# Engine queue waits on the SP, DVE and Pool queues, and matmul order in the transposed score step

A Trainium2 kernel in raw Bass, reviewed for correctness before it was run.

## The reference

~~~python
import numpy as np
import jax
import jax.numpy as jnp
def _softmax(x, axis=-1):
    return jax.nn.softmax(x, axis=axis)
def _gelu(x):
    return jax.nn.gelu(x, approximate=True)
def _silu(x):
    return jax.nn.silu(x)
def _sigmoid(x):
    return jax.nn.sigmoid(x)
def _layernorm(x, axis=-1, eps=1e-05):
    m = jnp.mean(x, axis=axis, keepdims=True)
    v = jnp.var(x, axis=axis, keepdims=True)
    return (x - m) / jnp.sqrt(v + eps)
def _scatter_add(tgt, idx, src, axis=0):
    return tgt.at[idx].add(src)
def _segment_sum(src, seg, n):
    return jax.ops.segment_sum(src, seg, n)
kernel_name = 'mk_seq_postln_d1_jaxref_r8_642313'
def setup_inputs(seed: int=0):
    np.random.seed(seed)
    _w = jnp.asarray
    def _L0_attn_setup():
        import jax, jax.numpy as jnp
        import numpy as np
        D_MODEL = 128
        NUM_HEADS = 16
        HEAD_DIM = D_MODEL // NUM_HEADS
        ALPHA = 1.0
        key = jax.random.key(seed)
        ks = jax.random.split(key, 9)
        B, T, D = (2, 256, D_MODEL)
        s = 1.0 / np.sqrt(D)
        inp = {'x': jax.random.normal(ks[0], (B, T, D), dtype=jnp.float32), 'Wq': jax.random.uniform(ks[1], (D, D), jnp.float32, -s, s), 'bq': jax.random.uniform(ks[2], (D,), jnp.float32, -s, s), 'Wk': jax.random.uniform(ks[3], (D, D), jnp.float32, -s, s), 'bk': jax.random.uniform(ks[4], (D,), jnp.float32, -s, s), 'Wv': jax.random.uniform(ks[5], (D, D), jnp.float32, -s, s), 'bv': jax.random.uniform(ks[6], (D,), jnp.float32, -s, s), 'Wo': jax.random.uniform(ks[7], (D, D), jnp.float32, -s, s), 'bo': jax.random.uniform(ks[8], (D,), jnp.float32, -s, s)}
        return inp
    _L0_attn_in = _L0_attn_setup()
    def _L0_ffn_setup():
        import jax, jax.numpy as jnp
        import numpy as np
        D_IN, D_HID = (128, 512)
        def _ternary(key, shape):
            return jax.random.randint(key, shape, -1, 2).astype(jnp.float32)
        def _tlin(x, w, s):
            return jnp.einsum('bsi,oi->bso', x, w) * s
        key = jax.random.key(seed)
        ks = jax.random.split(key, 12)
        inv = lambda fan: 1.0 / np.sqrt(fan).astype(np.float32)
        return {'x': jax.random.normal(ks[0], (4, 256, D_IN), dtype=jnp.float32), 'w1_w': _ternary(ks[1], (D_HID, D_IN)), 'w1_s': jax.random.uniform(ks[2], (D_HID,), dtype=jnp.float32) * inv(D_IN), 'w2_w': _ternary(ks[3], (D_HID, D_IN)), 'w2_s': jax.random.uniform(ks[4], (D_HID,), dtype=jnp.float32) * inv(D_IN), 'h1_w': _ternary(ks[5], (D_HID, D_HID)), 'h1_s': jax.random.uniform(ks[6], (D_HID,), dtype=jnp.float32) * inv(D_HID), 'h2_w': _ternary(ks[7], (D_HID, D_HID)), 'h2_s': jax.random.uniform(ks[8], (D_HID,), dtype=jnp.float32) * inv(D_HID), 'w3_w': _ternary(ks[9], (D_IN, D_HID)), 'w3_s': jax.random.uniform(ks[10], (D_IN,), dtype=jnp.float32) * inv(D_HID)}
    _L0_ffn_in = _L0_ffn_setup()
    _d = {'L0_attn_x': _L0_attn_in['x'], 'L0_attn_Wq': _L0_attn_in['Wq'], 'L0_attn_bq': _L0_attn_in['bq'], 'L0_attn_Wk': _L0_attn_in['Wk'], 'L0_attn_bk': _L0_attn_in['bk'], 'L0_attn_Wv': _L0_attn_in['Wv'], 'L0_attn_bv': _L0_attn_in['bv'], 'L0_attn_Wo': _L0_attn_in['Wo'], 'L0_attn_bo': _L0_attn_in['bo'], 'L0_ffn_w1_w': _L0_ffn_in['w1_w'], 'L0_ffn_w1_s': _L0_ffn_in['w1_s'], 'L0_ffn_w2_w': _L0_ffn_in['w2_w'], 'L0_ffn_w2_s': _L0_ffn_in['w2_s'], 'L0_ffn_h1_w': _L0_ffn_in['h1_w'], 'L0_ffn_h1_s': _L0_ffn_in['h1_s'], 'L0_ffn_h2_w': _L0_ffn_in['h2_w'], 'L0_ffn_h2_s': _L0_ffn_in['h2_s'], 'L0_ffn_w3_w': _L0_ffn_in['w3_w'], 'L0_ffn_w3_s': _L0_ffn_in['w3_s']}
    _x0 = _d['L0_attn_x']
    _d['L0_attn_x'] = jax.random.normal(jax.random.fold_in(jax.random.key(seed), 1), (32, 256, 128), dtype=_x0.dtype)
    del _x0
    return _d
def reference(L0_attn_x, L0_attn_Wq, L0_attn_bq, L0_attn_Wk, L0_attn_bk, L0_attn_Wv, L0_attn_bv, L0_attn_Wo, L0_attn_bo, L0_ffn_w1_w, L0_ffn_w1_s, L0_ffn_w2_w, L0_ffn_w2_s, L0_ffn_h1_w, L0_ffn_h1_s, L0_ffn_h2_w, L0_ffn_h2_s, L0_ffn_w3_w, L0_ffn_w3_s):
    def _L0_attn_ref(x, Wq, bq, Wk, bk, Wv, bv, Wo, bo):
        import jax, jax.numpy as jnp
        import numpy as np
        D_MODEL = 128
        NUM_HEADS = 16
        HEAD_DIM = D_MODEL // NUM_HEADS
        ALPHA = 1.0
        B, T, D = x.shape
        H, hd = (NUM_HEADS, HEAD_DIM)
        def split_heads(y):
            return y.reshape(B, T, H, hd).transpose(0, 2, 1, 3)
        Q = split_heads(x @ Wq.T + bq)
        K = split_heads(x @ Wk.T + bk)
        V = split_heads(x @ Wv.T + bv)
        scores = jnp.einsum('bhid,bhjd->bhij', Q, K) / jnp.sqrt(jnp.float32(hd))
        t = jnp.arange(T)
        delta = t[:, None] - t[None, :]
        causal_mask = delta < 0
        decay = jnp.where(causal_mask, 0.0, -delta.astype(jnp.float32) ** ALPHA)
        scores = jnp.where(causal_mask, -jnp.inf, scores) + decay
        attn = jax.nn.softmax(scores, axis=-1)
        out = jnp.einsum('bhij,bhjd->bhid', attn, V)
        out = out.transpose(0, 2, 1, 3).reshape(B, T, D)
        return out @ Wo.T + bo
    def _L0_ffn_ref(x, w1_w, w1_s, w2_w, w2_s, h1_w, h1_s, h2_w, h2_s, w3_w, w3_s):
        import jax, jax.numpy as jnp
        import numpy as np
        D_IN, D_HID = (128, 512)
        def _ternary(key, shape):
            return jax.random.randint(key, shape, -1, 2).astype(jnp.float32)
        def _tlin(x, w, s):
            return jnp.einsum('bsi,oi->bso', x, w) * s
        h = jax.nn.silu(_tlin(x, w1_w, w1_s)) * _tlin(x, w2_w, w2_s)
        h = jax.nn.gelu(_tlin(h, h1_w, h1_s), approximate=False)
        h = jax.nn.gelu(_tlin(h, h2_w, h2_s), approximate=False)
        return _tlin(h, w3_w, w3_s)
    x = L0_attn_x
    x = _layernorm(x + _L0_attn_ref(x, L0_attn_Wq, L0_attn_bq, L0_attn_Wk, L0_attn_bk, L0_attn_Wv, L0_attn_bv, L0_attn_Wo, L0_attn_bo), axis=-1)
    x = _layernorm(x + _L0_ffn_ref(x, L0_ffn_w1_w, L0_ffn_w1_s, L0_ffn_w2_w, L0_ffn_w2_s, L0_ffn_h1_w, L0_ffn_h1_s, L0_ffn_h2_w, L0_ffn_h2_s, L0_ffn_w3_w, L0_ffn_w3_s), axis=-1)
    return x
_drawn_inputs = setup_inputs
def setup_inputs(seed=0):
    import zlib
    import numpy as np
    out = dict(_drawn_inputs(seed))
    spreads = {}
    factors = {'L0_attn_bq': 8.0,
     'L0_attn_bk': 8.0,
     'L0_ffn_w1_w': 8.0,
     'L0_ffn_w1_s': 8.0,
     'L0_ffn_w2_w': 8.0,
     'L0_ffn_w2_s': 8.0,
     'L0_ffn_h1_w': 8.0,
     'L0_ffn_h1_s': 8.0,
     'L0_ffn_h2_w': 8.0,
     'L0_ffn_h2_s': 8.0,
     'L0_ffn_w3_w': 8.0,
     'L0_ffn_w3_s': 8.0}
    for name, (base, spread) in spreads.items():
        noise = np.random.default_rng([zlib.crc32(name.encode()), seed]).standard_normal(out[name].shape)
        drawn = base * np.exp(spread * noise) if base else spread * noise
        out[name] = jnp.asarray(drawn.astype(out[name].dtype))
    for name, factor in factors.items():
        out[name] = (out[name] * factor).astype(out[name].dtype)
    return out
~~~

## The kernel before

This version passed the check below.

Parts that the change does not touch are left out, as marked.

~~~python
from contextlib import ExitStack
import numpy as np
import concourse.bass as bass
from concourse import mybir
F32 = mybir.dt.float32
F32R = mybir.dt.float32r
BF16 = mybir.dt.bfloat16
I32 = mybir.dt.int32
ALU = mybir.AluOpType
ACT = mybir.ActivationFunctionType
AX_X = mybir.AxisListType.X
P = 128
B, T, D = 32, 256, 128
H, HD = 16, 8
FF = 512
KT = FF // P
PAIRS = B // 2
TOK = 2 * T
TT = TOK // P
U, C = 4, 4
HP = H // 2
BIG = -(2.0 ** 100)
LOWEST = -3.0e38
EPS = 1e-5
Q_PARTS, K_PARTS = "hlh", "hhl"
MAX_FIRST, MAX_STEP = 15, 16
MAXIMA = 2 * C * U
FIRST_PIECES = 5
PE_FILL = [
# ... lines 30 to 52 left out
ACT_FILL = [
# ... lines 54 to 65 left out
DVE_FILL = [
# ... lines 67 to 85 left out
POOL_FILL = [
# ... lines 87 to 94 left out
SP_FILL = [
# ... lines 96 to 103 left out
PE_ORDER = [
# ... lines 105 to 116 left out
ACT_ORDER = [
# ... lines 118 to 127 left out
DVE_ORDER = [
# ... lines 129 to 136 left out
POOL_ORDER = [
# ... lines 138 to 144 left out
SP_ORDER = [
# ... lines 146 to 152 left out
PE_DRAIN = [
# ... lines 154 to 160 left out
ACT_DRAIN = [
# ... lines 162 to 170 left out
DVE_DRAIN = [
# ... lines 172 to 176 left out
POOL_DRAIN = [
# ... lines 178 to 183 left out
SP_DRAIN = [
# ... lines 185 to 190 left out
ONE_KINDS = ("qq", "qk", "qv", "mT", "wo", "zt", "x1t")
FULL_SLOTS = range(2, PAIRS)
LAST = PAIRS - 1
# ... lines 194 to 200 left out
ONE_USES = [e for e in fill_steps(PE_FILL) + slot_steps(PE_ORDER, PE_DRAIN) if in_one(*e)]
ONE_USES_OF_FILL = len([e for e in fill_steps(PE_FILL) if in_one(*e)])
def build_layer(nc, x, xtok, wq, wk, wv, wo, vecs, bv, bo, w1, w2, h1, h2, w3, qrows, krows, out):
    ctx = ExitStack()
    with ctx:
        def sb(name, shape, dt=F32):
            return ctx.enter_context(nc.sbuf_tensor(name, shape, dt))
        def sem(name):
            return ctx.enter_context(nc.semaphore(name))
        class Signal:
            def __init__(self, name, per, unit=1):
                self.sem, self.per, self.unit = sem(name), per, unit
            def wait(self, eng, pair, k=None):
                v = (pair * self.per + (self.per if k is None else k)) * self.unit
                if isinstance(v, int) and v <= 0:
                    return
                eng.wait_ge(self.sem, v)
        wq_sb, wk_sb = sb("wq_sb", [P, D]), sb("wk_sb", [P, D])
        wv_sb, wo_sb = sb("wv_sb", [P, D]), sb("wo_sb", [P, D])
# ... lines 220 to 229 left out
        SPLIT = (("w1", FF), ("w2", FF), ("h1", KT * FF), ("h2", KT * FF), ("w3", KT * D))
# ... lines 231 to 265 left out
        ps = ctx.enter_context(nc.psum_tensor("ps", [P, 8, TOK], F32))
        SCORE, FB, PVB, ONE = ((0, 1), (2, 3)), (4, 5), 6, 7
# ... lines 268 to 303 left out
        spread = [Signal(f"spread{b}", 4, 16) for b in range(2)]
        rec_ready = Signal("rec_ready", 2)
        attT_ready = Signal("attT_ready", 2)
        l_full = Signal("l_full", 2)
        e_full = Signal("e_full", 2)
# ... lines 309 to 332 left out
        one_read = {("qq",): [(qklo_ready, 1)], ("qk",): [(qklo_ready, 2)], ("qv",): [(v_ready, 2)],
                    ("mT", 0): [(mT_lo_ready, 1)], ("mT", 1): [(mT_lo_ready, 2)],
                    ("wo",): [(zT_ready[0], 1)], ("x1t",): [(x1lo_ready, 1)],
                    ("zt", 2): [(ln_part[1], TT)]}
        def wait_one(eng, use):
            if use > 0:
                last, of = ONE_USES[use - 1]
                for signal, k in one_read[last]:
                    signal.wait(eng, of, k)
        def h0(q):
            return (qs[(LAST + 1) % 2], ks[(LAST + 1) % 2]) if q == LAST else (h_hi[0], h_lo[0])
        def gated(q, m):
            return pt[m][:].rearrange("p c k -> p (c k)")[:, 0:TOK] if q == LAST else hf[:, m, :]
        def max_col(c, u, it):
            n = (it * C + c) * U + u
            return slice(n, n + 1)
        def wait_max(signal, eng, q, k):
            signal.wait(eng, max(q - 1, 0), k - HP if q else k)
        def first_max(q, b, n, e=0):
            return 2 * HP * (2 * q + b - 1) + 2 * n + e
        def proj_bank(q, kind):
            return {"qk": FB[0], "qv": FB[1]}.get(kind, ONE) if q == 0 else ONE
        def wait_max_banks(eng, i, q):
            if i >= 2:
                wait_max(s_free, eng, q, i - 1)
            else:
                t_free.wait(eng, q - 1, 2 * HP - 1 + i)
        def wait_first_max_bank(eng, i):
            if i < 2:
                qklo_ready.wait(eng, 0, 2)
                v_ready.wait(eng, 0, 2)
            else:
                eng.wait_ge(s1_free, i - 1)
        def wait_exp_banks(eng, i, q):
            if i < 2 and q == 1:
                t_free.wait(eng, 0, 2 * HP - 1 + i)
            elif i < 2:
                wait_max(s_free, eng, q, (2 * HP if q else HP) - 1 + i)
            else:
                t_free.wait(eng, q, i - 1)
        def gate_bank(q, kind, m):
            return SCORE[m % 2][kind == "u"] if q == LAST else FB[kind == "u"]
        def wait_gate_bank(eng, kind, m, q):
            if q == LAST and m < 2:
                t_free.wait(eng, q, 2 * HP - 1 + m)
            elif q == LAST:
                (f_gate if kind == "g" else f_dve).wait(eng, q, m - 1)
            elif m:
                (f_gate if kind == "g" else f_dve).wait(eng, q, m)
            elif q == 0:
                eng.wait_ge(s1_free, first_max(2, 0, 0))
            else:
                f_gelu.wait(eng, q - 1)
        def wait_h_bank(eng, layer, m, q):
            n = (layer - 1) * KT + m
            if n >= 2:
                f_gelu.wait(eng, q, n - 1)
            elif q == LAST:
                f_gelu.wait(eng, q - 1)
            else:
                (f_gate, f_dve)[n].wait(eng, q)
        spare = [b[:] for b in (raw, attT, zT[0], x1T[0])] + [b[:].rearrange("p j d -> p (j d)") for b in (x1, o_tok)] + [
            zT[1][:], x1T[1][:]] + [hf[:, m, :] for m in range(3)]
        pieces = [(name, slice(c, c + FF)) for name, cols in SPLIT for c in range(0, cols, FF)]
        staged = [(name, cols, buf) for (name, cols), buf in zip(pieces, spare)]
        assert len(pieces) == len(spare)
        parts_of = (slice(0, FIRST_PIECES), slice(FIRST_PIECES, len(pieces)))
        steps_passed = {n: sem("passed_" + n) for n in ("sp", "dve", "pool")}
        def carry(eng, name):
            eng.sem_inc(steps_passed[name], 1)
        block = ctx.enter_context(nc.Block())
        @block.sync
        def _(sp):
            def load_x(q):
                sp.dma_start(xT[q % 2][:], x[q]).then_inc(x_loaded.sem, 16)
            load_x(0)
            for dst, src in ((wq_sb, wq), (vec_sb, vecs), (wk_sb, wk)):
                sp.dma_start(dst[:], src).then_inc(proj_in, 16)
            for i, src in enumerate((qrows, krows)):
                sp.dma_start(sg[:, i, :], src).then_inc(rows_in, 16)
            sp.dma_start(wv_sb[:], wv).then_inc(v_in, 16)
            sp.dma_start(bv_sb[:], bv.broadcast_to([P, D])).then_inc(v_in, 16)
            sp.dma_start(bo_sb[:], bo.broadcast_to([P, D])).then_inc(bo_in, 16)
            def run(steps):
                for s, q in steps:
                    kind, p = s[0], q % 2
                    if kind == "wload" and q == 0:
                        sp.dma_start(wo_sb[:], wo).then_inc(ffn_in, 16)
                    if kind == "wload":
                        for name, cols, buf in staged[parts_of[q]]:
                            sp.dma_start(buf, weights[name][:, cols]).then_inc((ffn_in, ffn2_in)[q], 16)
                    elif kind == "xload":
                        q_full.wait(sp, q - 2)
                        x_loaded.wait(sp, q - 1)
                        carry(sp, "sp")
                        load_x(q)
                    elif kind == "tload":
                        zT_ready[0].wait(sp, q - 1)
                        carry(sp, "sp")
                        sp.dma_start(x_tok[:], xtok[q]).then_inc(xtok_loaded.sem, 16)
                    elif kind in ("qstack", "kstack"):
                        w = ("qstack", "kstack").index(kind)
                        stack = (qs, ks)[w][p]
                        if q == 0:
                            sp.wait_ge(rows_done, ROWS_DONE)
                            carry(sp, "sp")
                        t_full.wait(sp, q - 2)
                        carry(sp, "sp")
                        if q == 1:
                            sp.wait_ge(rows1_done, 2 * U)
                            carry(sp, "sp")
                        qklo_ready.wait(sp, q, w + 1)
                        carry(sp, "sp")
                        if q:
                            part_cols, part_done = slice(0, TOK), stacked.sem
                        else:
                            part_cols, part_done = slice(s[1] * T, s[1] * T + T), half_stacked[s[1]]
                        for part, letter in enumerate((Q_PARTS, K_PARTS)[w]):
                            src = (qk_hi if letter == "h" else qk_lo)[w]
                            sp.dma_start(stack[part::4, :, part_cols].bitcast(F32),
                                         src[:, part_cols].bitcast(F32)).then_inc(part_done, 16)
                        if w == 0:
                            sp.dma_start(stack[MAX_FIRST::MAX_STEP, :, part_cols].bitcast(F32),
                                         no_max[:, part_cols].bitcast(F32)).then_inc(part_done, 16)
                    elif kind == "mTd":
                        _, b, lo = s
                        (mT_lo_ready if lo else mT_hi_ready).wait(sp, q, b + 1)
                        carry(sp, "sp")
                        for it in range(2):
                            cols = slice(b * T + it * P, b * T + it * P + P)
                            src = (mT_lo if lo else mT_hi)[C * U * it:C * U * (it + 1), :]
                            sp.dma_start(qs[p][MAX_FIRST + lo * MAX_STEP::32, :, cols].bitcast(F32),
                                         src.bitcast(F32)).then_inc(m_sent.sem, 16)
                    elif kind == "gather":
                        _, b, half = s
                        raw_ready.wait(sp, q, b + 1)
                        spread[b].wait(sp, q - 1)
                        carry(sp, "sp")
                        sp.dma_start(sums[b][64 * half:64 * half + 64, :],
                                     raw[1::8, half * T:(half + 1) * T]).then_inc(gathered[b].sem, 16)
                    elif kind == "repack":
                        _, b, half = s
                        raw_ready.wait(sp, q, b + 1)
                        attT_ready.wait(sp, q - 1, b + 1)
                        carry(sp, "sp")
                        sp.dma_start(num[64 * half:64 * half + 64, b * T:(b + 1) * T],
                                     raw[0::2, half * T:(half + 1) * T]).then_inc(repacked[b].sem, 16)
                    elif kind == "spread":
                        _, b, row = s
                        rec_ready.wait(sp, q, b + 1)
                        attT_ready.wait(sp, q - 1, b + 1)
                        carry(sp, "sp")
                        sp.dma_start(den[row::4, b * T:(b + 1) * T], sums[b][:]).then_inc(spread[b].sem, 16)
                    elif kind == "store":
                        ln_part[1].wait(sp, q)
                        carry(sp, "sp")
                        sp.dma_start(out[q], o_tok[:]).then_inc(stored.sem, 16)
            weights = {"w1": w1, "w2": w2, "h1": h1, "h2": h2, "w3": w3}
            run(fill_steps(SP_FILL) + slot_steps(SP_ORDER, SP_DRAIN))
            stored.wait(sp, PAIRS - 1)
        @block.tensor
        def _(pe):
            def slot_program(split_weights):
                def ff_group(acc, name, col, hi, lo, wait_hi, wait_lo):
                    n = len(col)
                    for k in range(n):
                        wait_hi(k)
                        pe.matmul(acc, w_hi[name][:, col[k]:col[k] + P], hi(k), start=(k == 0), stop=False)
                        if split_weights:
                            pe.matmul(acc, w_lo[name][:, col[k]:col[k] + P], hi(k),
                                      start=False, stop=False)
                    for k in range(n):
                        wait_lo(k)
                        last = pe.matmul(acc, w_hi[name][:, col[k]:col[k] + P], lo(k),
                                         start=False, stop=(k == n - 1))
                    return last
                def run(steps):
                    for s, q in steps:
# ... lines 511 to 513 left out
                        if kind in ("qq", "qk"):
                            w = ("qq", "qk").index(kind)
                            x_loaded.wait(pe, q)
                            pe.matmul(ps[:, proj_bank(q, kind), :], (wq_sb, wk_sb)[w][:], xT[p][:],
                                      start=True, stop=True).then_inc(q_full.sem, 1)
                        elif kind == "qv":
                            x_loaded.wait(pe, q)
                            if q == 0:
                                pe.wait_ge(v_in, 32)
                            for j in range(TT):
                                last = pe.matmul(ps[:, proj_bank(q, kind), j * P:(j + 1) * P], xT[p][:, j * P:(j + 1) * P],
                                                 wv_sb[:], start=True, stop=True)
                            last.then_inc(q_full.sem, 1)
                        elif kind == "s":
                            _, b, n = s
# ... lines 529 to 534 left out
                            heads = []
                            for e, bank in enumerate(banks):
                                c = 2 * (n % 2) + e
                                rows = slice(32 * c, 32 * c + 32)
                                heads.append((bank, qs[p][rows, u, b * T:(b + 1) * T],
                                              ks[p][rows, u, b * T:(b + 1) * T]))
                            for bank, qr, kr in heads:
                                pe.matmul(ps[:, bank, 0:T], qr[:, P:T], kr, start=True, stop=False,
                                          skip_group_check=True)
                            for bank, qr, kr in heads:
                                last = pe.matmul(ps[:, bank, T:T + P], qr[:, 0:P], kr[:, 0:P], start=False,
                                                 stop=True, skip_group_check=True)
                            last.then_inc(s_full.sem, 1)
                        elif kind == "s1":
                            _, b, n, e = s
                            u, c, bank = n // 2, 2 * (n % 2) + e, FB[e]
                            if (q, n, e) == (0, 0, 0):
                                pe.wait_ge(half_stacked[1], 16 * 7)
                            elif (b, n, e) == (0, 0, 0):
                                stacked.wait(pe, 0)
                            wait_first_max_bank(pe, first_max(q, b, n, e))
                            qr = qs[p][32 * c:32 * c + 32, u, b * T:(b + 1) * T]
                            kr = ks[p][32 * c:32 * c + 32, u, b * T:(b + 1) * T]
                            pe.matmul(ps[:, bank, 0:T], qr[:, P:T], kr, start=True, stop=False,
                                      skip_group_check=True)
                            pe.matmul(ps[:, bank, T:T + P], qr[:, 0:P], kr[:, 0:P], start=False,
                                      stop=True, skip_group_check=True).then_inc(s1_full, 1)
                        elif kind == "mT":
                            b = s[1]
# ... lines 564 to 568 left out
                                pe.wait_ge(m32_clear, 2)
                            pe.transpose(ps[:, ONE, 0:P], m32[b][:], ident[:]).then_inc(mT_full.sem, 1)
                        elif kind == "st":
                            _, b, n = s
                            u, banks = n // 2, SCORE[n % 2]
                            if n == 0:
                                m_sent.wait(pe, q, 4 * b + 4)
                            wait_exp_banks(pe, HP * b + n, q)
                            for e, bank in enumerate(banks):
                                c = 2 * (n % 2) + e
                                qr = qs[p][32 * c:32 * c + 32, u, b * T:(b + 1) * T]
                                kr = ks[p][32 * c:32 * c + 32, u, b * T:(b + 1) * T]
                                pe.matmul(ps[:, bank, 0:P], kr[:, P:T], qr[:, P:T], start=True, stop=False,
                                          skip_group_check=True)
                                last = pe.matmul(ps[:, bank, P:P + T], kr[:, 0:P], qr, start=False,
                                                 stop=True, skip_group_check=True)
                            last.then_inc(t_full.sem, 1)
                        elif kind == "pv":
                            _, b, u = s
                            half, odd = u // 2, u % 2
                            masked.wait(pe, q, HP * b + 2 * u + 2)
                            if u == 0:
                                if b == 0:
                                    v_ready.wait(pe, q)
                                    zT_ready[1].wait(pe, q - 2)
                                raw_ready.wait(pe, q, b)
                            o = half * T
                            for kb in (0, 1):
                                for c in range(C):
                                    acc = ps[32 * c:32 * c + 32, PVB, o + P * kb:o + T]
                                    pr = pt[u][:, c, P:P + T] if kb == 0 else pt[u][:, c, 0:P]
                                    last = pe.matmul(acc, vst[p][:, 2 * b + kb, u, c, :], pr,
                                                     start=(kb == 0 and not odd), stop=(kb == 1 and odd == 1),
                                                     skip_group_check=True)
                            last.then_inc(pv_done.sem, 1)
                        elif kind == "wo":
                            if q == 0:
                                pe.wait_ge(ffn_in, 16 * (1 + FIRST_PIECES))
                            attT_ready.wait(pe, q)
                            for j in range(TT):
                                last = pe.matmul(ps[:, ONE, j * P:(j + 1) * P], attT[:, j * P:(j + 1) * P],
                                                 wo_sb[:], start=True, stop=True)
                            last.then_inc(l_full.sem, 1)
                        elif kind == "zt":
                            zT_ready[1].wait(pe, q)
                            for j in range(TT):
                                last = pe.transpose(ps[:, ONE, j * P:(j + 1) * P],
                                                    zT[1][:, j * P:(j + 1) * P], ident[:])
                            last.then_inc(e_full.sem, 1)
                        elif kind == "x1t":
                            ln_part[0].wait(pe, q)
                            for j in range(TT):
                                last = pe.transpose(ps[:, ONE, j * P:(j + 1) * P], x1[:, j, :], ident[:])
                            last.then_inc(l_full.sem, 1)
                        elif kind in ("g", "u"):
                            m = s[1]
# ... lines 625 to 650 left out
                        elif kind == "w3h":
                            raw_ready.wait(pe, q + 1, 2 if q + 1 < PAIRS else 0)
                            for k in range(KT):
                                hhi_ready.wait(pe, q, KT + k + 1)
                                pe.matmul(ps[:, W3_BANK, :], w_hi["w3"][:, k * D:(k + 1) * D], h_hi[0][:, k, :],
                                          start=(k == 0), stop=False, skip_group_check=True)
                                if split_weights:
                                    pe.matmul(ps[:, W3_BANK, :], w_lo["w3"][:, k * D:(k + 1) * D], h_hi[0][:, k, :],
                                              start=False, stop=False, skip_group_check=True)
                        elif kind == "w3l":
                            for k in range(KT):
                                hlo_ready.wait(pe, q, KT + k + 1)
                                last = pe.matmul(ps[:, W3_BANK, :], w_hi["w3"][:, k * D:(k + 1) * D], h_lo[0][:, k, :],
                                                 start=False, stop=(k == KT - 1), skip_group_check=True)
                            last.then_inc(e_full.sem, 1)
                return run
            pe.wait_ge(pool_const, POOL_CONSTS)
            pe.wait_ge(proj_in, 16 * PROJ_LOADS)
            pe.wait_ge(bq_ready, 2)
            slot_program(split_weights=True)(fill_steps(PE_FILL))
            pe.wait_ge(lo_summed, 1)
            wait_one(pe, ONE_USES_OF_FILL)
            pe.matmul(ps[0:1, ONE, 0:1], lo_all[:], ones_col[:], start=True, stop=True).then_inc(lo_product, 1)
            pe.wait_ge(flag_ready, 1)
            flag = pe.value_load(lo_flag[0:1, 0:1].bitcast(I32))
            with pe.If(flag == 0):
                slot_program(split_weights=False)(slot_steps(PE_ORDER, PE_DRAIN))
            with pe.Else():
                slot_program(split_weights=True)(slot_steps(PE_ORDER, PE_DRAIN))
        @block.scalar
        def _(act):
# ... lines 682 to 686 left out
            def run(steps):
                for s, q in steps:
# ... lines 689 to 699 left out
                    elif kind == "exp":
                        _, b, n = s
                        u, c = n // 2, 2 * (n % 2)
                        first, last = SCORE[n % 2]
                        t_full.wait(act, q, HP * b + n + 1)
                        if c == 0:
# ... lines 706 to 796 left out
        def _(dve):
# ... lines 798 to 811 left out
            def run(steps):
                for s, q in steps:
# ... lines 814 to 835 left out
                        for odd in range(2):
                            nc.vector.tensor_tensor(
                                vv[:, :, :, odd, :, 16 * odd:16 * odd + 16:2],
                                pv[:, :, :, odd],
                                bb[:, :, :, odd].broadcast_to([P, TT, 2, C, HD]),
                                ALU.add).then_inc(v_ready.sem, 1)
                    elif kind == "smax":
                        _, b, n = s
                        u, c = n // 2, 2 * (n % 2)
                        wait_max(s_full, dve, q, HP * b + n + 1)
                        if n == 0:
                            mT_full.wait(dve, q - 1, b + 1)
                        carry(dve, "dve")
                        for e, bank in enumerate(SCORE[n % 2]):
                            for it, cols, mask in ((1, slice(0, T), causal[:]), (0, slice(T, T + P), causal[:, P:T])):
                                part = nc.vector.tensor_tensor_reduce(
                                    ps[:, bank, cols], ps[:, bank, cols], mask, 1.0, LOWEST,
                                    ALU.add, ALU.max, m32[b][:, max_col(c + e, u, it)])
                        part.then_inc(s_free.sem, 1)
                    elif kind == "smax1":
                        _, b, n, e = s
                        u, c, bank = n // 2, 2 * (n % 2) + e, FB[e]
                        dve.wait_ge(s1_full, first_max(q, b, n, e) + 1)
                        if (n, e) == (0, 0):
                            mT_full.wait(dve, q - 1, b + 1)
                        carry(dve, "dve")
                        for it, cols, mask in ((1, slice(0, T), causal[:]), (0, slice(T, T + P), causal[:, P:T])):
                            part = nc.vector.tensor_tensor_reduce(
                                ps[:, bank, cols], ps[:, bank, cols], mask, 1.0, LOWEST,
                                ALU.add, ALU.max, m32[b][:, max_col(c, u, it)])
                        part.then_inc(s1_free, 1)
                    elif kind == "mTc":
                        b = s[1]
                        mT_full.wait(dve, q, b + 1)
                        m_sent.wait(dve, q, 4 * b)
                        nc.vector.tensor_scalar(mT_hi[:], ps[0:MAXIMA, ONE, 0:P], -1.0, None, ALU.mult
                                                ).then_inc(mT_hi_ready.sem, 1)
                    elif kind == "mTl":
# ... lines 874 to 888 left out
                    elif kind == "arec":
                        b = s[1]
                        gathered[b].wait(dve, q)
                        nc.vector.reciprocal(sums[b][:], sums[b][:]).then_inc(rec_ready.sem, 1)
                    elif kind == "res1":
                        l_full.wait(dve, q, 1)
# ... lines 895 to 898 left out
                    elif kind == "lnstat":
                        n = s[1] - 1
                        if n:
                            e_full.wait(dve, q, 2)
                        else:
                            zT_ready[0].wait(dve, q)
                        src = ps[:, ONE, :] if n else zT[0][:]
                        ln_part[n].wait(dve, q - 1)
                        for j in range(TT):
                            nc.vector.bn_stats(st6[n][:, j, :], src[:, j * P:(j + 1) * P]).then_inc(ln_stats[n].sem, 1)
                        for j in range(TT):
                            if j == 0:
                                ln_stats[n].wait(dve, q)
                                carry(dve, "dve")
                            nc.vector.bn_aggr(mv[n][:, j, :], st6[n][:, j, :]).then_inc(ln_mv[n].sem, 1)
                    elif s == ("lnnorm", 2):
                        ln_rstd[1].wait(dve, q)
                        stored.wait(dve, q - 1)
                        for j in range(TT):
                            nc.vector.tensor_scalar(
                                o_tok[:, j, :], ps[:, ONE, j * P:(j + 1) * P], mv[1][:, j, 0:1],
                                rstd[1][:, j:j + 1], ALU.subtract, ALU.mult).then_inc(ln_part[1].sem, 1)
                    elif kind == "x1lo":
                        x1T_ready.wait(dve, q)
                        nc.vector.tensor_tensor(x1lo[:], ps[:, ONE, :], x1hi[:].bitcast(F32),
                                                ALU.subtract).then_inc(x1lo_ready.sem, 1)
# ... lines 925 to 951 left out
                    elif kind == "w_mx":
                        for n in range(len(staged))[parts_of[q]]:
                            name, cols, _ = staged[n]
                            dve.wait_ge(split_lo, n + 1)
                            nc.vector.tensor_reduce(lo_max[:, n:n + 1], w_lo[name][:, cols].bitcast(F32), AX_X,
                                                    ALU.max, apply_absolute_value=True).then_inc(split_mx, 1)
                    elif kind == "res2":
                        e_full.wait(dve, q, 1)
# ... lines 960 to 970 left out
        def _(pool):
# ... lines 972 to 975 left out
            nc.gpsimd.memset(table_in[:], 0.0).then_inc(pool_const, 1)
            pool.wait_ge(pool_const, 5)
            nc.gpsimd.affine_select(out=ident[:], in_=ident[:], compare_op=ALU.not_equal, fill=1.0, base=0,
                                    pattern=[[-1, P]], channel_multiplier=1).then_inc(pool_const, 1)
            nc.gpsimd.affine_select(out=causal[:], in_=causal[:], compare_op=ALU.is_ge, fill=BIG, base=P,
                                    pattern=[[-1, T]], channel_multiplier=1).then_inc(pool_const, 1)
            for i in range(2):
                nc.gpsimd.memset(vst[i][:], 0.0).then_inc(vst_zero, 1)
            def run(steps):
                for s, q in steps:
                    kind, p = s[0], q % 2
                    if kind == "sel":
                        _, b, n = s
                        u, c = n // 2, 2 * (n % 2)
                        t_free.wait(pool, q, HP * b + n + 1)
                        carry(pool, "pool")
                        diag = pt[u][:, c:c + 2, 0:2 * P]
                        nc.gpsimd.affine_select(out=diag, in_=diag, compare_op=ALU.is_ge, fill=0.0, base=0,
                                                pattern=[[0, 2], [0, 2], [1, P]],
                                                channel_multiplier=-1).then_inc(masked.sem, 1)
                    elif kind == "rstd":
                        n = s[1] - 1
                        ln_mv[n].wait(pool, q)
                        carry(pool, "pool")
                        nc.gpsimd.tensor_scalar(ve[n][:], mv[n][:, :, 1], EPS, None, ALU.add
                                                ).then_inc(ln_ve[n].sem, 1)
                        if n == 0:
                            nc.gpsimd.tensor_scalar(neg_mean[:], mv[0][:, :, 0], -1.0, None, ALU.mult
                                                    ).then_inc(ln_neg.sem, 1)
                        ln_ve[n].wait(pool, q)
                        nc.gpsimd.tensor_tensor(rstd[n][:], ve[n][:], neg_half[:], ALU.pow
                                                ).then_inc(ln_rstd[n].sem, 1)
                        if n == 0:
                            ln_neg.wait(pool, q)
                            carry(pool, "pool")
                            ln_rstd[0].wait(pool, q)
                            nc.gpsimd.tensor_tensor(shift[:], neg_mean[:], rstd[0][:], ALU.mult
                                                    ).then_inc(ln_shift.sem, 1)
                    elif kind == "amul":
                        b = s[1]
                        l_full.wait(pool, q - 1, 1)
                        carry(pool, "pool")
                        repacked[b].wait(pool, q)
                        spread[b].wait(pool, q)
                        nc.gpsimd.tensor_tensor(attT[:, b * T:(b + 1) * T], num[:, b * T:(b + 1) * T],
                                                den[:, b * T:(b + 1) * T], ALU.mult).then_inc(attT_ready.sem, 1)
                    elif kind == "xbo":
                        if q == 0:
                            pool.wait_ge(bo_in, 16)
                            carry(pool, "pool")
                        xtok_loaded.wait(pool, q)
                        nc.gpsimd.tensor_tensor(x_tok[:], x_tok[:], bo_sb[:].unsqueeze(1).broadcast_to([P, TT, D]),
                                                ALU.add).then_inc(xb_ready.sem, 1)
                    elif kind == "w_lo":
                        for n in range(len(staged))[parts_of[q]]:
                            name, cols, buf = staged[n]
                            pool.wait_ge(split_hi, n + 1)
                            nc.gpsimd.tensor_tensor(w_lo[name][:, cols], buf, w_hi[name][:, cols].bitcast(F32),
                                                    ALU.subtract).then_inc(split_lo, 1)
                    elif kind in ("glo", "hlo"):
                        layer, m = (0, s[1]) if kind == "glo" else (s[1], s[2])
                        n = layer * KT + m
                        if layer:
                            hhi_ready.wait(pool, q, n - KT + 1)
                            nc.gpsimd.tensor_tensor(h_lo[layer % 2][:, m, :], hf[:, n % 4, :],
                                                    h_hi[layer % 2][:, m, :].bitcast(F32),
                                                    ALU.subtract).then_inc(hlo_ready.sem, 1)
                        else:
                            h0hi_ready.wait(pool, q, m + 1)
                            hi, lo = h0(q)
                            nc.gpsimd.tensor_tensor(lo[:, m, :], gated(q, m), hi[:, m, :].bitcast(F32),
                                                    ALU.subtract).then_inc(h0lo_ready.sem, 1)
            run(fill_steps(POOL_FILL) + slot_steps(POOL_ORDER, POOL_DRAIN))
PROJ_LOADS = 3
POOL_CONSTS = 7
ROWS_DONE = 1 + 2 * U
def stack_rows():
    pos = np.tile(np.arange(T), 2).astype(np.float32)
# ... lines 1054 to 1056 left out
    q[:, 7], k[:, 7] = -pos, 1.0
    for row, edge in ((11, 64), (19, 192)):
        q[:, row], k[:, row] = np.where(pos < edge, BIG, 0.0), (pos >= edge)
    k[:, MAX_FIRST::MAX_STEP] = 1.0
    return q.reshape(P, TOK), k.reshape(P, TOK)
def kernel(**inputs):
# ... lines 1063 to 1085 left out
    }
    nc = _bacc.Bacc("TRN2", target_bir_lowering=False, num_devices=1)
    feed, args = {}, []
    for name, v in arrays.items():
        feed[f"in_{name}"] = np.ascontiguousarray(v)
        args.append(nc.dram_tensor(f"in_{name}", v.shape, _mybir.dt.from_np(v.dtype), kind="ExternalInput").ap())
    out = nc.dram_tensor("out_0", (PAIRS, P, TT, D), F32, kind="ExternalOutput").ap()
# ... lines 1093 to 1097 left out
~~~

## The change

The change trims instruction overhead from the attention slots. It drops the helper that issued a `sem_inc` after selected waits on SP, DVE and Pool, so that those waits stand directly in front of the DMA or compute instruction they guard. The four `spread` DMAs of a batch now wait once, at row 0, with the earlier-arriving signal first. In the `st` step each bank now gets its 256-column matmul first and its 128-column matmul second.

~~~diff
--- before.py
+++ after.py
@@ -396,11 +396,8 @@
         pieces = [(name, slice(c, c + FF)) for name, cols in SPLIT for c in range(0, cols, FF)]
         staged = [(name, cols, buf) for (name, cols), buf in zip(pieces, spare)]
         assert len(pieces) == len(spare)
         parts_of = (slice(0, FIRST_PIECES), slice(FIRST_PIECES, len(pieces)))
-        steps_passed = {n: sem("passed_" + n) for n in ("sp", "dve", "pool")}
-        def carry(eng, name):
-            eng.sem_inc(steps_passed[name], 1)
         block = ctx.enter_context(nc.Block())
         @block.sync
         def _(sp):
             def load_x(q):
@@ -423,27 +420,21 @@
                             sp.dma_start(buf, weights[name][:, cols]).then_inc((ffn_in, ffn2_in)[q], 16)
                     elif kind == "xload":
                         q_full.wait(sp, q - 2)
                         x_loaded.wait(sp, q - 1)
-                        carry(sp, "sp")
                         load_x(q)
                     elif kind == "tload":
                         zT_ready[0].wait(sp, q - 1)
-                        carry(sp, "sp")
                         sp.dma_start(x_tok[:], xtok[q]).then_inc(xtok_loaded.sem, 16)
                     elif kind in ("qstack", "kstack"):
                         w = ("qstack", "kstack").index(kind)
                         stack = (qs, ks)[w][p]
                         if q == 0:
                             sp.wait_ge(rows_done, ROWS_DONE)
-                            carry(sp, "sp")
                         t_full.wait(sp, q - 2)
-                        carry(sp, "sp")
                         if q == 1:
                             sp.wait_ge(rows1_done, 2 * U)
-                            carry(sp, "sp")
                         qklo_ready.wait(sp, q, w + 1)
-                        carry(sp, "sp")
                         if q:
                             part_cols, part_done = slice(0, TOK), stacked.sem
                         else:
                             part_cols, part_done = slice(s[1] * T, s[1] * T + T), half_stacked[s[1]]
@@ -456,9 +447,8 @@
                                          no_max[:, part_cols].bitcast(F32)).then_inc(part_done, 16)
                     elif kind == "mTd":
                         _, b, lo = s
                         (mT_lo_ready if lo else mT_hi_ready).wait(sp, q, b + 1)
-                        carry(sp, "sp")
                         for it in range(2):
                             cols = slice(b * T + it * P, b * T + it * P + P)
                             src = (mT_lo if lo else mT_hi)[C * U * it:C * U * (it + 1), :]
                             sp.dma_start(qs[p][MAX_FIRST + lo * MAX_STEP::32, :, cols].bitcast(F32),
@@ -466,27 +456,24 @@
                     elif kind == "gather":
                         _, b, half = s
                         raw_ready.wait(sp, q, b + 1)
                         spread[b].wait(sp, q - 1)
-                        carry(sp, "sp")
                         sp.dma_start(sums[b][64 * half:64 * half + 64, :],
                                      raw[1::8, half * T:(half + 1) * T]).then_inc(gathered[b].sem, 16)
                     elif kind == "repack":
                         _, b, half = s
                         raw_ready.wait(sp, q, b + 1)
                         attT_ready.wait(sp, q - 1, b + 1)
-                        carry(sp, "sp")
                         sp.dma_start(num[64 * half:64 * half + 64, b * T:(b + 1) * T],
                                      raw[0::2, half * T:(half + 1) * T]).then_inc(repacked[b].sem, 16)
                     elif kind == "spread":
                         _, b, row = s
-                        rec_ready.wait(sp, q, b + 1)
-                        attT_ready.wait(sp, q - 1, b + 1)
-                        carry(sp, "sp")
+                        if row == 0:
+                            attT_ready.wait(sp, q - 1, b + 1)
+                            rec_ready.wait(sp, q, b + 1)
                         sp.dma_start(den[row::4, b * T:(b + 1) * T], sums[b][:]).then_inc(spread[b].sem, 16)
                     elif kind == "store":
                         ln_part[1].wait(sp, q)
-                        carry(sp, "sp")
                         sp.dma_start(out[q], o_tok[:]).then_inc(stored.sem, 16)
             weights = {"w1": w1, "w2": w2, "h1": h1, "h2": h2, "w3": w3}
             run(fill_steps(SP_FILL) + slot_steps(SP_ORDER, SP_DRAIN))
             stored.wait(sp, PAIRS - 1)
@@ -577,11 +564,11 @@
                             for e, bank in enumerate(banks):
                                 c = 2 * (n % 2) + e
                                 qr = qs[p][32 * c:32 * c + 32, u, b * T:(b + 1) * T]
                                 kr = ks[p][32 * c:32 * c + 32, u, b * T:(b + 1) * T]
-                                pe.matmul(ps[:, bank, 0:P], kr[:, P:T], qr[:, P:T], start=True, stop=False,
+                                pe.matmul(ps[:, bank, P:P + T], kr[:, 0:P], qr, start=True, stop=False,
                                           skip_group_check=True)
-                                last = pe.matmul(ps[:, bank, P:P + T], kr[:, 0:P], qr, start=False,
+                                last = pe.matmul(ps[:, bank, 0:P], kr[:, P:T], qr[:, P:T], start=False,
                                                  stop=True, skip_group_check=True)
                             last.then_inc(t_full.sem, 1)
                         elif kind == "pv":
                             _, b, u = s
@@ -844,9 +831,8 @@
                         u, c = n // 2, 2 * (n % 2)
                         wait_max(s_full, dve, q, HP * b + n + 1)
                         if n == 0:
                             mT_full.wait(dve, q - 1, b + 1)
-                        carry(dve, "dve")
                         for e, bank in enumerate(SCORE[n % 2]):
                             for it, cols, mask in ((1, slice(0, T), causal[:]), (0, slice(T, T + P), causal[:, P:T])):
                                 part = nc.vector.tensor_tensor_reduce(
                                     ps[:, bank, cols], ps[:, bank, cols], mask, 1.0, LOWEST,
@@ -857,9 +843,8 @@
                         u, c, bank = n // 2, 2 * (n % 2) + e, FB[e]
                         dve.wait_ge(s1_full, first_max(q, b, n, e) + 1)
                         if (n, e) == (0, 0):
                             mT_full.wait(dve, q - 1, b + 1)
-                        carry(dve, "dve")
                         for it, cols, mask in ((1, slice(0, T), causal[:]), (0, slice(T, T + P), causal[:, P:T])):
                             part = nc.vector.tensor_tensor_reduce(
                                 ps[:, bank, cols], ps[:, bank, cols], mask, 1.0, LOWEST,
                                 ALU.add, ALU.max, m32[b][:, max_col(c, u, it)])
@@ -908,9 +893,8 @@
                             nc.vector.bn_stats(st6[n][:, j, :], src[:, j * P:(j + 1) * P]).then_inc(ln_stats[n].sem, 1)
                         for j in range(TT):
                             if j == 0:
                                 ln_stats[n].wait(dve, q)
-                                carry(dve, "dve")
                             nc.vector.bn_aggr(mv[n][:, j, :], st6[n][:, j, :]).then_inc(ln_mv[n].sem, 1)
                     elif s == ("lnnorm", 2):
                         ln_rstd[1].wait(dve, q)
                         stored.wait(dve, q - 1)
@@ -987,17 +971,15 @@
                     if kind == "sel":
                         _, b, n = s
                         u, c = n // 2, 2 * (n % 2)
                         t_free.wait(pool, q, HP * b + n + 1)
-                        carry(pool, "pool")
                         diag = pt[u][:, c:c + 2, 0:2 * P]
                         nc.gpsimd.affine_select(out=diag, in_=diag, compare_op=ALU.is_ge, fill=0.0, base=0,
                                                 pattern=[[0, 2], [0, 2], [1, P]],
                                                 channel_multiplier=-1).then_inc(masked.sem, 1)
                     elif kind == "rstd":
                         n = s[1] - 1
                         ln_mv[n].wait(pool, q)
-                        carry(pool, "pool")
                         nc.gpsimd.tensor_scalar(ve[n][:], mv[n][:, :, 1], EPS, None, ALU.add
                                                 ).then_inc(ln_ve[n].sem, 1)
                         if n == 0:
                             nc.gpsimd.tensor_scalar(neg_mean[:], mv[0][:, :, 0], -1.0, None, ALU.mult
@@ -1006,24 +988,21 @@
                         nc.gpsimd.tensor_tensor(rstd[n][:], ve[n][:], neg_half[:], ALU.pow
                                                 ).then_inc(ln_rstd[n].sem, 1)
                         if n == 0:
                             ln_neg.wait(pool, q)
-                            carry(pool, "pool")
                             ln_rstd[0].wait(pool, q)
                             nc.gpsimd.tensor_tensor(shift[:], neg_mean[:], rstd[0][:], ALU.mult
                                                     ).then_inc(ln_shift.sem, 1)
                     elif kind == "amul":
                         b = s[1]
                         l_full.wait(pool, q - 1, 1)
-                        carry(pool, "pool")
                         repacked[b].wait(pool, q)
                         spread[b].wait(pool, q)
                         nc.gpsimd.tensor_tensor(attT[:, b * T:(b + 1) * T], num[:, b * T:(b + 1) * T],
                                                 den[:, b * T:(b + 1) * T], ALU.mult).then_inc(attT_ready.sem, 1)
                     elif kind == "xbo":
                         if q == 0:
                             pool.wait_ge(bo_in, 16)
-                            carry(pool, "pool")
                         xtok_loaded.wait(pool, q)
                         nc.gpsimd.tensor_tensor(x_tok[:], x_tok[:], bo_sb[:].unsqueeze(1).broadcast_to([P, TT, D]),
                                                 ALU.add).then_inc(xb_ready.sem, 1)
                     elif kind == "w_lo":
~~~

## The check

The check is the build for the chip, then a run in the instruction-level simulator with its race detector on. The run must end, and the outputs must be finite and agree with the reference within bounds. The ways it can end:

A. it passes
B. a data race: two accesses to the same memory (SBUF, PSUM or DRAM) that nothing orders, a PSUM bank conflict among them
C. a semaphore race: a wait that different increments can meet, or an increment or clear that is not ordered with a wait and can change what the wait sees
D. deadlock or hang: instructions wait on each other for ever, whether the build finds the cycle, the simulator stops, or the run times out
E. NaN or inf turns up in an output or on the way
F. wrong values: finite, but they differ from the reference by more than the check allows
G. a read of memory that was never written or still holds another tile's data, or an access out of bounds
H. the build refuses the kernel: no space, an operand or instruction that the hardware rules do not allow, or a check of the builder such as low-precision accumulation
I. the chip stops the program with an error

## The review, before the run

**`st` order and PSUM bits (most direct effect on values).** Each SCORE bank holds 512 fp32. The step now writes columns 128..383 with `start=True`, then columns 0..127 with `start=False`.

- The PSUM page of the Trainium skill says that a first matmul clears the written bits over the whole 2 KiB bank holding the output, for the quadrants it writes. It does not matter which bytes of the bank are written.
- Both matmuls write all 128 partitions, so columns 0..127 are clear and the second matmul overwrites stale data instead of adding to it.
- The ranges are disjoint and cover the same 384 columns as before. Operands match their ranges: `kr[:, 0:P]` with all of `qr`, and `kr[:, P:T]` with `qr[:, P:T]`.
- The old order already relied on bits beyond the first write being cleared.
- `last` is still the final matmul of the second bank, so `t_full` rises once per step. Matmuls complete in order, and the `s` step already signals from a 128-column matmul that follows 256-column ones.
- `wait_exp_banks` and `m_sent.wait(pe, q, 4 * b + 4)` still precede every write.

**Removed `carry` increments.** Semaphores `passed_sp`, `passed_dve` and `passed_pool` appear only in `sem_inc`; no shown line waits on them. Their removal can neither starve a wait nor change a count. Every wait that stood before a `carry` remains, apart from those of `spread` rows 1 to 3. The question left is whether order still flows through a wait standing directly before a DMA or compute instruction.

- *To later instructions of the same engine.* `lnnorm 2` waits on `ln_rstd[1]` and `stored`, then issues four `tensor_scalar` instructions. It never had a carry, and instructions 1..3 need `stored` to rewrite `o_tok`. `smax`, `smax1`, `bn_aggr` and `neg_mean` now use that same form.
- *Across engines.* `sel` matters: `pv` reads columns 256..383 of `pt`, which ACT wrote and the select does not touch. The order is exp, `t_free`, select, `masked`, PE. A similar chain was already accepted without a carry. `amul` waits on `repacked`, then signals `attT_ready`, and SP relies on that before the next `repack` rewrites `num`.
- *One-time waits.* `rows_done` at q=0, `rows1_done` at q=1 and `bo_in` at q=0 stay in queue order ahead of later trips.

**Number of consecutive waits.** `qstack` has at most two live waits for any q, because `t_full.wait(sp, q - 2)` drops out for q below 2. `amul` has three. PE already takes four in a row before `pv` (masked, `v_ready`, `zT_ready[1]`, `raw_ready`). No new builder limit is visible.

**`spread` waits.** Row 0 waits for `attT_ready(q-1, b+1)`, which frees `den`, and `rec_ready(q, b+1)`, which makes `sums` ready. Rows 1..3 follow on the same SP queue. A DMA's wait is taken by the issuing sequencer before dispatch, so later rows cannot pass it.

- This needs row 0 of each (b, q) to come first in `SP_ORDER`, `SP_FILL` and `SP_DRAIN`, which are not shown. It is the natural order, and the `row == 0` test is written for it.
- Four DMAs of 16 still make the 64 that one `spread` slot counts.
- The next slot's increments follow `attT_ready`, which Pool raises only after waiting for the full previous count. `gather` also waits on `spread[b]` for q-1.
- The two waits are a conjunction, so swapping them adds no cycle.

**Other DMA reuse.** `x_loaded.wait(sp, q - 1)` still keeps two x loads from mixing on one semaphore. `q_full(q-2)` guards `xT`, `t_full(q-2)` guards the stacks, and `ln_part[1]` guards the store. `mTd` waits on its ready signal, and DVE still waits on `m_sent` before it rewrites `mT_hi`.

**Numerics, shapes, dtypes.** No operand shape or dtype changes. No sum gains or loses a term, and no buffer is read earlier than its signal.

**Least trusted place.** The cross-engine chains that now pass through a directly attached wait, `sel` and the SP DMAs above all, together with the unseen order of the `spread` rows. Either would show as an unordered pair of accesses.

A 0.70, B 0.14, C 0.05, D 0.03, E 0.01, F 0.04, G 0.01, H 0.01, I 0.01

Forecast: A

## The result

The version passed the check. It also gave the right result on a Trainium2 chip.

## Which parts matter

Each of these was run through the same check:

- the change without its part at lines 400 to 431 (from `steps_passed = {n: sem("passed_" + n) for n in ("sp", "dve", "pool")}`) of the kernel before: passed the check

## Why

The full change passed the check. The version that keeps the old text at lines 400 to 431 also passed. Those lines hold the helper and the increments of `xload` and `tload`, so putting these back makes no difference to the verdict. The other parts were not run apart, and what follows about them comes from the code.

**Removed increments.** The semaphores in `steps_passed` are raised by `eng.sem_inc(steps_passed[name], 1)`, and no printed line waits on them. Taking the increments away therefore starves no wait and shifts no count. Apart from `spread`, every wait before a removed `carry` is still there. For example, `t_free.wait(pool, q, HP * b + n + 1)` still precedes the select. Had a wait been deleted along with its `carry`, the select could have touched `pt` before the signal (not run).

**Order through a wait that stands directly before an instruction.** In `smax`, four `tensor_tensor_reduce` instructions follow the step's wait (two waits where `n == 0`), and instructions two to four depend on the engine's queue order. `lnnorm 2` had that form in the accepted version: `stored.wait(dve, q - 1)`, then four `tensor_scalar` writes to `o_tok`. The pass shows that the race detector found no unordered pair in the new places. The case across engines is `sel`. The select covers `0:2 * P` of `pt`, but `pv` also reads columns 256 to 383. The order runs from `t_free` through the select to `masked` and on to PE. It held with no increment between wait and select.

**`spread`.** Four DMAs of 16 make 64 on `spread[b]`, the amount that `Signal(f"spread{b}", 4, 16)` counts per trip. Row 0 now takes both waits, and rows 1 to 3 follow on the same SP queue. `attT_ready.wait(sp, q - 1, b + 1)` protects `den` from being overwritten while `amul` of the previous trip reads it. `rec_ready.wait(sp, q, b + 1)` makes the reciprocals in `sums` ready. `amul` waits for the whole count of a trip before it raises `attT_ready`, so increments of two trips do not mix. If another row stood ahead of row 0 in an SP list, that DMA could read `sums` before the reciprocal (not run). The SP lists are not printed. That row 0 comes first is an inference from the pass.

**The score step.** The matmul with `start=True` now writes columns 128 to 383, and the one with `start=False` writes columns 0 to 127. By the PSUM page of the Trainium skill, the starting matmul clears the written bits of the whole bank in the quadrants it writes, and both matmuls write all 128 partitions. The second therefore overwrites what earlier use left. The ranges are disjoint and together cover the same 384 columns as before. The slip to fear is moving the matmuls but leaving `start=True` on the 128-column one. The 256-column matmul would then go first without clearing, and would add to old scores wherever the bits are set (not run). `last` is still bound to the final matmul of the second bank, so `t_full` rises once, after both banks.

**What the evidence does not settle.** It does not show whether the removed increments ever served a purpose outside this check, nor how much time the change saves. The `spread` edit and the matmul swap have no run of their own.

## On a chip

The result states that this version also gave the right result on a Trainium2 chip, which the simulator pass alone would have left open. The PSUM page of the Trainium skill says that the chip raises no error when written bits are misused and that only a comparison with a reference shows it. One correct run does not prove that every ordering holds under other timing; nothing shown settles that.

## The review in hindsight

The forecast was right. Two steps decided it. The first was the observation that the `passed_` semaphores "appear only in `sem_inc`; no shown line waits on them", which reduced the removals to a question of ordering. The second was to look for the same bare form in accepted code: `lnnorm 2` "never had a carry" and still relied on one wait for four instructions.

The treatment of the score step was sound as well. It compared the two column ranges and noted that the flag that clears the bank is on the matmul issued first.

The review placed its largest doubt, 0.14 on B, on the directly attached waits and on the order of the `spread` rows. That doubt was reasonable, since the row order rests on lines that are left out. For the `sel` chain the text says that "A similar chain was already accepted without a carry" and goes on to `amul`. That example holds: the `carry` in `amul` stood after its `l_full` wait, and the `repacked` and `spread` waits that followed had none. The text names the `repacked` wait but does not say that the `carry` stood before it; saying so would have made the argument easier to check.

## What to carry to other kernels

When bookkeeping increments are removed, first search for any wait on their semaphores, then check that each real wait still stands before the instruction it guards. When a wait is moved to the first of several DMAs on one queue, check that this DMA comes first in every step list and that the increments per trip still match the waits. When matmuls that share a PSUM bank and one start flag are reordered, check that the flag is on the one now issued first, that this one writes every quadrant the others write, and that no other group is still open there, because on trn2 it clears the written bits of the whole bank in the quadrants it writes.
